# A change to a kernel

A Trainium2 kernel in raw Bass. Each change is traced through the code before it is run; then its result is given, and at the end why.

## The inputs

From the reference program:

~~~python
kernel_name = 'mk_gnn_resnorm_d2_gnn_r8_4ca959'
~~~

The reference program's inputs, by name, type and shape:

~~~text
x: float32 [1250, 512]
src: int32 [40000]
dst: int32 [40000]
edge_attr_64: float32 [40000, 64]
L0_gnn_ln1_g: float32 [512]
L0_gnn_ln1_b: float32 [512]
L0_gnn_Wl: float32 [512, 512]
L0_gnn_Wr: float32 [512, 512]
L0_gnn_att: float32 [8, 64]
L0_gnn_gat_bias: float32 [512]
L0_gnn_ln2_g: float32 [512]
L0_gnn_ln2_b: float32 [512]
L0_gnn_W1: float32 [512, 2048]
L0_gnn_b1: float32 [2048]
L0_gnn_W2: float32 [2048, 512]
L0_gnn_b2: float32 [512]
L1_gnn_W_e: float32 [64, 512]
L1_gnn_b_e: float32 [512]
L1_gnn_W1: float32 [512, 1024]
L1_gnn_b1: float32 [1024]
L1_gnn_g1: float32 [1024]
L1_gnn_beta1: float32 [1024]
L1_gnn_W2: float32 [1024, 512]
L1_gnn_b2: float32 [512]
L1_gnn_g2: float32 [512]
L1_gnn_beta2: float32 [512]
L1_gnn_eps: float32 []
~~~

## The kernel

This version passes the check below. Parts that the changes do not touch are left out, as marked.

~~~python
from contextlib import ExitStack
import numpy as np
import concourse.bass as bass
from concourse import mybir
P = 128
N, D, E = 1250, 512, 40000
H = 8
C = D // H
FC = D // P
ED = 64
F1 = 2048
F2 = 1024
NT = (N + P - 1) // P
NP = NT * P
# ... lines 15 to 27 stand in the diff
CT = T // CH
# ... lines 29 to 35 stand in the diff
FR = mybir.dt.float32r
I32 = mybir.dt.int32
AX = mybir.AxisListType.X
def need(eng, sem, n):
    if not isinstance(n, int) or n > 0:
        eng.wait_ge(sem, n)
def gnn_kernel(nc, x, src, dst, ea, ln1_g, ln1_b, Wl, Wr, att, gat_bias, ln2_g, ln2_b, W1, b1, W2, b2,
               W_e, b_e, V1, c1, g1, beta1, V2, c2, g2, beta2, eps, out):
    with ExitStack() as ctx:
        def sem(name):
            return ctx.enter_context(nc.semaphore(name))
        def dram(name, shape, dt=F32):
# ... lines 48 to 54 stand in the diff
            t = nc.alloc_sbuf_tensor_at(name, shape, dt, offset=region[0])
            region[0] += (size + 31) // 32 * 32
            return t
        base = [17408]
        ident = put(base, "ident", [P, P])
        iota = put(base, "iota", [P, P])
        iota_i = put(base, "iota_i", [P, P], I32)
        ones = put(base, "ones", [P, P])
        x_sb = put(base, "x_sb", [P, NT, D])
        acc = put(base, "acc", [P, NT, RW])
        e_all = put(base, "e_all", [P, T * H])
        drel = put(base, "drel", [P, T])
        src_idx = put(base, "src_idx", [P, T], I32)
# ... lines 68 to 73 stand in the diff
               ("beta1", beta1, F2 // P), ("c2", c2, FC), ("g2", g2, FC), ("beta2", beta2, FC))
        NPAR = sum(k for _, _, k in PAR)
# ... lines 76 to 78 left out
        for name, _, k in PAR:
            par_at[name] = (at, at + k)
# ... lines 81 to 87 stand in the diff
        shift_dn, shift_up = put(base, "shift_dn", [P, P]), put(base, "shift_up", [P, P])
        stats = put(base, "stats", [P, NT, 6])
# ... lines 90 to 97 left out
        ring = [lo]
        gat = put(ring, "gat", [P, UN, RW])
# ... lines 100 to 127 stand in the diff
        ngb = put(rs, "ngb", [P, NG])
# ... lines 129 to 142 stand in the diff
        perm = fwd
        permk = bwd
        rowbuf = put(rb, "rowbuf", [1, 6, P])
        rw = [hi]
# ... lines 147 to 150 left out
        lnz = put(rh, "lnz", [P, 2, D])
        assert rh[0] <= hi, (rh[0], hi)
# ... lines 153 to 181 stand in the diff
        block = ctx.enter_context(nc.Block())
        @block.sync
        def _(sp):
            sp.dma_start(dst_i[0:125, :], dst.rearrange("(p f) -> p f", p=125)).then_inc(S["dst_in"], 16)
            sp.wait_ge(S["cst"], 1)
            for t in range(NT):
                r = P if t < NT - 1 else LAST
                sp.dma_start(x_sb[0:r, t, :], x[t * P:t * P + r, :]).then_inc(x_tile[t], 16)
            sp.dma_start(Wlr[:, 0], Wl.rearrange("(c p) n -> p c n", p=P)).then_inc(S["wqkv_in"], 16)
            sp.dma_start(Wlr[:, 1], Wr.rearrange("(c p) n -> p c n", p=P)).then_inc(S["wqkv_in"], 16)
# ... lines 192 to 210 stand in the diff
            for t in range(NT):
                sp.wait_ge(S["x2_ready"], t + 1)
                sp.dma_start(x2_tab[t * P:(t + 1) * P, :], vrow[:, t, :]).then_inc(S["x2_stored"], 16)
            for half in range(2):
                sp.dma_start(We2[half * ED:(half + 1) * ED, :], W_e[:, :]).then_inc(S["we_in"], 16)
# ... lines 216 to 223 stand in the diff
            with sp.Fori(1, Q) as q:
                edge_features(q)
            sp.wait_ge(S["acc2_done"], NG)
            sp.dma_start(V2_sb[:], V2.rearrange("(c p) n -> p c n", p=P)).then_inc(S["v2_in"], 16)
            for t in range(NT):
                r = P if t < NT - 1 else LAST
                sp.wait_ge(S["fin_ready"], t + 1)
# ... lines 231 to 234 left out
        def _(pool):
# ... lines 236 to 247 left out
            g.memset(shift_up[:], 1.0).then_inc(S["cst"], 1)
            pool.wait_ge(S["cst"], 12)
            for m, off in ((ident, 0), (shift_dn, H), (shift_up, -H)):
                g.affine_select(out=m[:], in_=m[:], compare_op=ALU.is_equal, fill=0.0, base=off,
                                pattern=[[-1, P]], channel_multiplier=1).then_inc(S["cst"], 1)
            for t_, a in ((att_bc, att.rearrange("h c -> (h c)")), (gb_bc, gat_bias), (b2_bc, b2), (be_bc, b_e)):
# ... lines 254 to 270 stand in the diff
            gather(0, "a", xl_tab, RW, S["z_ready"])
            with pool.Fori(1, Q) as q:
                gather(q, "a", xl_tab, RW, S["z_ready"])
            pool.wait_ge(S["z_ready"], T)
# ... lines 275 to 282 left out
        def _(act):
            a = nc.scalar
            for name, v, _ in PAR:
                r0, r1 = par_at[name]
                act.dma_start(par_row[r0:r1, :], v.rearrange("(c p) -> c p", p=P)).then_inc(S["par_in"], 16)
            act.dma_start(src_pad[0:E].rearrange("(p f) -> p f", p=16),
                          src.rearrange("(p f) -> p f", p=16)).then_inc(S["pad_in"], 16)
            act.dma_start(dst_pad[0:E].rearrange("(p f) -> p f", p=16),
                          dst.rearrange("(p f) -> p f", p=16)).then_inc(S["pad_in"], 16)
# ... lines 292 to 304 stand in the diff
            def affine_T(t, bank, mm, gcol, bcol, ready):
# ... lines 306 to 309 left out
                i.then_inc(ready, 1)
            ln_root(S["ln1"], 3)
            act.wait_ge(S["par_ready"], 1)
            for t in range(NT + 1):
                if t < NT:
                    affine_T(t, t % 2, S["ztT"], ln1gc, ln1bc, S["hT_ready"])
                if t > 0:
# ... lines 317 to 320 left out
                    a.copy(xl_sb[:, u % 2, 0:D], ps[:, 2 + u % 2, :]).then_inc(S["xl_cp"], 1)
                    act.wait_ge(S["xr_mm"], u + 1)
                    if u == NT - 1:
                        act.wait_ge(S["cst"], 3)
# ... lines 325 to 351 stand in the diff
            for t in range(NT):
                affine_T(t, t % 2, S["z2T"], ln2gc, ln2bc, S["h2T_ready"])
            n = 0
            for ch in range(3):
# ... lines 356 to 358 left out
                for f in range(F1 // P):
                    act.wait_ge(S["f1_mm"], n + 1)
                    a.activation(hid[:, f, 0:w], ps[:, 2 + n % 2, 0:w], ACT.Gelu,
# ... lines 362 to 379 stand in the diff
                messages(q, False, False)
            messages(Q - 1, False, True)
            for t in range(NT):
                act.wait_ge(S["hhT_p"], t + 1)
                a.copy(hT[:, :, t * P:(t + 1) * P], ps[:, t % 2, :].rearrange("p (c n) -> p c n", c=FC)).then_inc(S["hhT_ready"], 1)
# ... lines 385 to 414 left out
        def _(dve):
            v = nc.vector
            count = [0]
            def link(ins):
                count[0] += 1
                ins.then_inc(S["dvec"], 1)
                dve.wait_ge(S["dvec"], count[0])
            v.memset(ones[:], 1.0).then_inc(S["cstv"], 1)
            dve.wait_ge(S["cst"], 9)
# ... lines 424 to 426 left out
            dve.wait_ge(S["dst_in"], 16)
            link(v.tensor_copy(dst_f[0:125, :], dst_i[0:125, :]))
# ... lines 429 to 446 stand in the diff
                                 gexc.unsqueeze(1).broadcast_to([1, NG, NT]), ALU.is_ge))
            link(v.tensor_tensor(gprod[:], gcmp[:], db.unsqueeze(1).broadcast_to([1, NG, NT]), ALU.mult))
# ... lines 449 to 465 stand in the diff
                for t in range(NT):
# ... lines 467 to 479 left out
            for t in range(NT + 2):
# ... lines 481 to 484 left out
                if t >= 2:
# ... lines 486 to 493 left out
                    if u == NT - 1:
                        dve.wait_ge(S["cst"], 3)
                    link(v.tensor_copy(xr_hi[:, u, D:RW], srow[:, 0, :]))
# ... lines 497 to 504 stand in the diff
            dve.wait_ge(S["listT"], 2)
# ... lines 506 to 510 left out
            v.tensor_copy(by_tile(src_idx), from_lists(1)).then_inc(S["lists_ready"], 1)
            link(v.tensor_copy(by_tile(dcol), from_lists(0)))
            link(v.scalar_tensor_tensor(by_tile(drel), ngb_t, -float(P), by_tile(dcol), ALU.mult, ALU.add))
# ... lines 514 to 559 stand in the diff
            link(v.tensor_copy(cols[:, 0:1], KX[:, 0:1]))
            link(v.tensor_copy(cols[:, 1:2], KX[:, CL - 1:CL]))
            link(v.tensor_tensor(cols[:, 2:3], cols[:, 0:1], cols[:, 1:2], ALU.is_equal))
            v.memset(rowbuf[:], 0.0).then_inc(S["colp"], 1)
# ... lines 564 to 588 left out
                v.tensor_copy(cols[:, k0 + 4:k0 + 5], ps[:, 2, 0:1]).then_inc(S["carry_c"], 1)
# ... lines 590 to 592 left out
            v.tensor_tensor(X[:], X[:], bwd[:], ALU.subtract).then_inc(S["m_ready"], 1)
# ... lines 594 to 658 left out
            for t in range(NT):
# ... lines 660 to 665 stand in the diff
                    dve.wait_ge(gath["d"][u], 16 * q + 16)
                    dve.wait_ge(S["tw_done"], i + 1)
                    need(dve, S["m2_ready"], i - 3)
                    v.tensor_tensor(zbuf[:, u % 4, 0:D], gat[:, u, 0:D], ps[:, 4 + u % 2, :], ALU.add).then_inc(S["t_ready"], 1)
                    if u % TPG == 1 and not (first and h == 0):
                        add_sums(G - 1, 1 - h, ps[:, 2 * (1 - h), :], D, S["acc2_done"], S["ag2_done"])
# ... lines 672 to 677 stand in the diff
            with dve.Fori(1, Q - 1) as q:
# ... lines 679 to 711 left out
        def _(pe):
            tm = nc.tensor
            pe.wait_ge(S["cnt_ready"], 1)
# ... lines 715 to 721 stand in the diff
            def transpose_rows(o, i):
                for c in range(FC):
                    m = tm.transpose(o[:, c * P:(c + 1) * P], i[:, c * P:(c + 1) * P], ident[:])
                return m
# ... lines 726 to 743 left out
            for j in range(2):
                pe.wait_ge(S["lists_f"], j + 1)
                pe.wait_ge(S["hT_ready"], NT)
                for k in range(TPG):
# ... lines 748 to 757 stand in the diff
                    pe.wait_ge(S["ot_ready"], G + 1)
                need(pe, S["z_ready"], i - 1)
                k = u % TPG
                w = onehotT[:, h, k * P:(k + 1) * P]
                for part, tab in enumerate((xr_hi, xr_lo)):
                    m = tm.matmul(ps[:, u % 2, :], w, tab[:, bass.ds(n, 1), 0:D], start=(part == 0), stop=(part == 1))
# ... lines 764 to 799 stand in the diff
            pe.wait_ge(S["xl_dve"], NT)
            pe.wait_ge(S["cstv"], 3)
# ... lines 802 to 805 left out
            phase_a(0, True, False)
# ... lines 807 to 819 stand in the diff
            for way in range(2):
                shift = shift_dn if way == 0 else shift_up
                k0 = 3 + 6 * way
                pe.wait_ge(S["colp"], 1 + way)
                tm.matmul(ps[:, 0, 2 * way:2 * way + 1], shift[:], cols[:, 1 - way:2 - way], start=True, stop=True).then_inc(S["colp_p"], 1)
                pe.wait_ge(S["colp"], 2 + way)
# ... lines 826 to 832 left out
            for b in range(6):
                if b >= 4:
                    pe.wait_ge(S["ex_back"], b - 3)
                for k in range(min(4, CT - 4 * b)):
                    m = tm.transpose(ps[:, b % 4, k * P:(k + 1) * P], X[:, (4 * b + k) * P:(4 * b + k + 1) * P], ident[:])
                m.then_inc(S["exT"], 1)
            def sum_by_dst(q, first, last):
# ... lines 840 to 846 stand in the diff
                    tm.matmul(o[:, 0:D], onehot[:, h, k, :], zbuf[:, u, 0:D], start=(k == 0), stop=(k == TPG - 1))
                    tm.matmul(o[:, D:RW], onehot[:, h, k, :], e_all[:, bass.ds(i * H, H)], start=(k == 0),
                              stop=(k == TPG - 1)).then_inc(S["agg_done"], 1)
            pe.wait_ge(S["ex_back"], 6)
# ... lines 851 to 863 left out
            for ch in range(3):
# ... lines 865 to 873 left out
                for t in range(4 * ch, 4 * ch + w // P):
                    if t >= 2:
                        pe.wait_ge(S["u_ready"], t - 1)
                    for f in range(F1 // P):
                        if t == 4 * ch:
                            pe.wait_ge(S["hid_ready"], ch * (F1 // P) + f + 1)
                        m = tm.matmul(ps[:, 4 + t % 2, :], hid[:, f, (t - 4 * ch) * P:(t - 4 * ch + 1) * P], W2_sb[:, f, :],
# ... lines 881 to 903 stand in the diff
                          stop=(k == TPG - 1)).then_inc(S["ag2_done"], 1)
            def phase_d(q, first, last):
                for u in range(UN):
# ... lines 907 to 909 left out
                    if not (last and u >= UN - 2):
# ... lines 911 to 917 stand in the diff
            edge_project(1, 1, 0, 0)
# ... lines 919 to 922 left out
            pe.wait_ge(S["acc2_done"], NG)
# ... lines 924 to 985 left out
~~~

## The check

Each version is built for the chip and then run in the instruction-level simulator with its race detector on. The run must end, and the outputs must be finite and agree with the reference within bounds. A version can fail by a data race, a semaphore race, a deadlock, NaN or inf, wrong values, a read of memory that it has not written, or a refusal by the build. The simulator fills memory that was never written with NaN and refuses most reads of bytes that still belong to an earlier tile.

## Change 1, to the kernel above

~~~diff
--- before.py
+++ after.py
@@ -15,13 +15,16 @@
 LAST = N - (NT - 1) * P
 TPG = 4
 GE = TPG * P
-NG = (E + NT * (GE - 1)) // GE
+NC = (E + GE - 1) // GE + 1
+NG = NC - 1 + NT - 1
 NG += NG % 2
 T = NG * TPG
 UN = 2 * TPG
 Q = NG // 2
 RW = D + H
-EP = E + GE
+EP = NC * GE
+NPAD = EP - E
+PADP = max(d for d in range(1, P + 1) if NPAD % d == 0)
 PAD_DST = 4000
 KEY = 4096
 CH = P // H
@@ -29,7 +32,7 @@
 CL = CT * P
 BIG = 1.0e30
 LN_EPS = 1e-5
-MAXK = (E + GE - 1) // GE + 1
+SPLIT = 3
 ALU = mybir.AluOpType
 ACT = mybir.ActivationFunctionType
 F32 = mybir.dt.float32
@@ -48,7 +51,7 @@
             return nc.dram_tensor(name, shape, dt).ap()
         src_pad, dst_pad = dram("src_pad", [EP], I32), dram("dst_pad", [EP], I32)
         ea_pad = dram("ea_pad", [EP, ED])
-        grp_dst, grp_src = dram("grp_dst", [NG, GE], I32), dram("grp_src", [NG, GE], I32)
+        e_scr = dram("e_scr", [2 * H, T * P])
         xl_tab, x2_tab = dram("xl_tab", [NP, RW]), dram("x2_tab", [NP, D])
         def put(region, name, shape, dt=F32):
             size = int(np.prod(shape[1:])) * 4
@@ -68,6 +71,7 @@
         key = put(base, "key", [P, T])
         ng_i = put(base, "ng_i", [1, NG], I32)
         s_i = put(base, "s_i", [1, NG], I32)
+        chunk_i = put(base, "chunk_i", [NG, 1], I32)
         idx_stage = put(base, "idx_stage", [P, UN], I32)
         PAR = (("ln1_g", ln1_g, FC), ("ln1_b", ln1_b, FC), ("att", att.rearrange("h c -> (h c)"), FC),
                ("ln2_g", ln2_g, FC), ("ln2_b", ln2_b, FC), ("b1", b1, F1 // P), ("c1", c1, F2 // P), ("g1", g1, F2 // P),
@@ -81,7 +85,9 @@
             at += k
         (ln1gc, ln1bc, attc, ln2gc, ln2bc, b1c, c1c, g1c, be1c, c2c, g2c, be2c) = (
             par[:, lo_:hi_] for lo_, hi_ in par_at.values())
-        attblk = put(base, "attblk", [P, FC, 2])
+        att_parts = put(base, "att_parts", [P, FC * 2 * H], FR)
+        att_full = put(base, "att_full", [P, FC * 2 * H])
+        att8 = put(base, "att8", [P, 2, FC])
         epsc = put(base, "epsc", [P, 1])
         att_bc = put(base, "att_bc", [P, D])
         gb_bc, b2_bc, be_bc = (put(base, n, [P, D]) for n in ("gb_bc", "b2_bc", "be_bc"))
@@ -100,28 +106,29 @@
         onehot = put(ring, "onehot", [P, 2, TPG, P])
         onehotT = put(ring, "onehotT", [P, 2, GE], FR)
         zbuf = put(ring, "zbuf", [P, UN, RW])
-        zrel = put(ring, "zrel", [P, 2, D])
-        slin = put(ring, "slin", [P, 2, TPG, H])
-        ea_g = put(ring, "ea_g", [P, 2, TPG * ED])
-        eaT = put(ring, "eaT", [P, 2, 2, P])
-        We2 = put(ring, "We2", [P, D])
+        est = put(ring, "est", [2 * H, 2, GE])
         hi = ring[0]
         ra = [hi]
         xr_hi = put(ra, "xr_hi", [P, NT, RW], FR)
         xr_lo = put(ra, "xr_lo", [P, NT, RW], FR)
         ra_end = ra[0]
+        rz = [ra_end]
         Wlr = put(ra, "Wlr", [P, 2, FC, D])
         zt = put(ra, "zt", [P, 2, D])
+        zr_hi = put(rz, "zr_hi", [P, 2, SPLIT, 2 * P], FR)
+        zr_lo = put(rz, "zr_lo", [P, 2, SPLIT, 2 * P], FR)
+        zr_full = put(rz, "zr_full", [P, 2, FC - SPLIT, 2 * P])
         rs = [lo]
         dst_i = put(rs, "dst_i", [P, E // 125], I32)
         dst_f = put(rs, "dst_f", [P, E // 125])
+        rl = [rs[0]]
         cmp = put(rs, "cmp", [P, NT, E // 125])
         bounds_i = put(rs, "bounds_i", [P, 16], I32)
         bounds = put(rs, "bounds", [P, 16])
         cnt = put(rs, "cnt", [P, 16])
         iotaK_i, iotaK = put(rs, "iotaK_i", [1, P], I32), put(rs, "iotaK", [1, P])
         rows = put(rs, "rows", [1, 12, 16])
-        kcmp = put(rs, "kcmp", [1, NT, MAXK])
+        kcmp = put(rs, "kcmp", [1, NT, NC - 1])
         gcmp = put(rs, "gcmp", [1, NG, NT])
         gprod = put(rs, "gprod", [1, NG, NT])
         ngf, sf = put(rs, "ngf", [1, NG]), put(rs, "sf", [1, NG])
@@ -129,14 +136,13 @@
         xl_sb = put(rs, "xl_sb", [P, 2, RW])
         prod = put(rs, "prod", [P, 2, D])
         srow = put(rs, "srow", [P, 2, H])
-        pads_i = put(rs, "pads_i", [4, GE // 4], I32)
-        padz_i = put(rs, "padz_i", [4, GE // 4], I32)
-        padz = put(rs, "padz", [P, GE * ED // P])
-        rl = [rs[0]]
+        pads_i = put(rs, "pads_i", [4, NPAD // 4], I32)
+        padz_i = put(rs, "padz_i", [4, NPAD // 4], I32)
+        padz = put(rs, "padz", [PADP, NPAD * ED // PADP])
         lst_i = put(rl, "lst_i", [NG, 2, GE], I32)
         lst_f = put(rl, "lst_f", [NG, 2, GE])
         dcol = put(rl, "dcol", [P, T])
-        assert rl[0] <= hi, (rl[0], hi)
+        assert max(rl[0], rs[0]) <= hi, (rl[0], rs[0], hi)
         rb = [hi]
         X, KX, fwd, bwd = (put(rb, n, [P, CL]) for n in ("X", "KX", "fwd", "bwd"))
         pen = put(rb, "pen", [P, CL + 16])
@@ -153,29 +159,36 @@
         vrow = put([lo], "vrow", [P, NT, D])
         rv = [hi]
         V1_sb = put(rv, "V1_sb", [P, FC, F2])
+        rd = [rv[0]]
         uT = put(rv, "uT", [P, F2 // P, NP])
+        ea_g = put(rd, "ea_g", [P, 2, TPG * ED])
+        ea_hl = put(rd, "ea_hl", [P, 2, TPG, 2 * ED], FR)
+        eaT = put(rd, "eaT", [P, 2, GE], FR)
+        We2 = put(rd, "We2", [P, D])
+        We_hi, We_lo = put(rd, "We_hi", [P, D], FR), put(rd, "We_lo", [P, D], FR)
         rv2 = [lo]
         yT = put(rv2, "yT", [P, FC, NP])
         fin = put(rv2, "fin", [P, 2, D])
         V2_sb = put(rv2, "V2_sb", [P, F2 // P, D])
         assert rv2[0] <= hi, (rv2[0], hi)
-        end = max(r[0] for r in (ra, rb, rw, rv))
+        end = max(r[0] for r in (ra, rz, rb, rw, rv, rd))
         assert end <= 229344, (lo, hi, end)
         ps = ctx.enter_context(nc.psum_tensor("ps", [P, 8, D], F32))
         psf = ps[:].rearrange("p b n -> p (b n)")
         ps_row = [psf[:, 2 * s * D:2 * s * D + RW] for s in range(2)]
-        names = """x_in dst_in wqkv_in par_in bc_in pad_in cst cstv cnt_ready rp_ready tab_ready ngb_ready lists_written
+        names = """dst_in wqkv_in par_in bc_in pad_in cst cstv cnt_ready rp_ready tab_ready ngb_ready chunk_ready
         lists_in lists_f listT lists_ready ln1 zt_ready ztT hT_ready xl_mm xr_mm xl_cp xr_cp xl_dve xr_dve
-        ot_p ot_ready o_ready xr_done z_ready t_done relu_done a_done e_done
-        perm_ready xk_p xk_ready pen_ready chain colp_p colp rowp rowv carry_p carry carry_c m_ready ex_ready exT ex_back
+        ot_p ot_ready o_ready xr_done z_ready t_done hi_ready lo_ready sc_done e_out slin_ready es_loaded
+        perm_ready xk_p k_ready xs_ready pen_ready chain colp_p colp rowp rowv carry_p carry carry_c m_ready ex_ready exT ex_back
         o2_ready msg_ready agg_done acc_done x1_ready w_in ln2 z2_ready z2T h2T_ready f1_mm hid_ready f2_mm u_ready
-        x2_ready x2_stored we_in v2_in ea_p ea_ready tw_done t_ready m2_ready o3_ready ag2_done acc2_done v_in hhT_p hhT_ready
+        x2_ready x2_stored we_in We_ready v2_in ea_hi ea_split ea_p ea_ready tw_done t_ready m2_ready o3_ready ag2_done acc2_done v_in hhT_p hhT_ready
         u_mm u_cp bn1 bn1s sT_ready y_mm y_cp bn2 bn2s yT_ready yb_p v_ready ln4 fin_ready
         gate dvec par_T par_ready""".split()
         S = {n: sem(n) for n in names}
         gath = {ph: [sem(f"gath_{ph}{i}") for i in range(UN)] for ph in "acd"}
         staged = {ph: sem(f"staged_{ph}") for ph in "acd"}
         ea_in = [sem(f"ea_in{i}") for i in range(2)]
+        est_stored = [sem(f"est_stored{i}") for i in range(2)]
         xl_stored = [sem(f"xl_stored{i}") for i in range(2)]
         out_stored = [sem(f"out_stored{i}") for i in range(2)]
         x_tile = [sem(f"x_tile{t}") for t in range(NT)]
@@ -192,19 +205,22 @@
             k = 320
             sp.dma_start(ea_pad[0:E, :].rearrange("(a b) c -> a (b c)", a=k),
                          ea.rearrange("(a b) c -> a (b c)", a=k)).then_inc(S["pad_in"], 16)
-            sp.wait_ge(S["tab_ready"], 1)
-            sp.wait_ge(S["pad_in"], 6 * 16)
-            with sp.Fori(0, NG) as g:
-                s = sp.value_load(s_i[0:1, bass.ds(g, 1)], min_val=0, max_val=E)
-                sp.dma_start(grp_dst[bass.ds(g, 1), :],
-                             dst_pad[bass.ds(s, GE)].rearrange("(a n) -> a n", a=1)).then_inc(S["lists_written"], 16)
-            sp.wait_ge(S["lists_written"], 2 * NG * 16)
-            sp.dma_start(lst_i[:, 0, :], grp_dst[:, :]).then_inc(S["lists_in"], 16)
-            sp.dma_start(lst_i[:, 1, :], grp_src[:, :]).then_inc(S["lists_in"], 16)
             for t in range(NT):
                 sp.wait_ge(S["xl_cp"], t + 1)
                 sp.wait_ge(S["xl_dve"], t + 1)
                 sp.dma_start(xl_tab[t * P:(t + 1) * P, :], xl_sb[:, t % 2, :]).then_inc(xl_stored[t % 2], 16)
+            def store_scores(q):
+                for h in range(2):
+                    sp.wait_ge(S["e_out"], 2 * q + h + 1)
+                    sp.dma_start(e_scr[:, bass.ds((2 * q + h) * GE, GE)], est[:, h, :]).then_inc(est_stored[h], 16)
+            store_scores(0)
+            with sp.Fori(1, Q) as q:
+                store_scores(q)
+            for half in est_stored:
+                sp.wait_ge(half, Q * 16)
+            sp.wait_ge(S["sc_done"], T // 2)
+            for j in range(CH):
+                sp.dma_start(X[j * H:(j + 1) * H, :], e_scr[0:H, j * CL:(j + 1) * CL]).then_inc(S["es_loaded"], 16)
             sp.wait_ge(S["ex_back"], 6)
             sp.dma_start(W1_sb[:], W1.rearrange("(c p) n -> p c n", p=P)).then_inc(S["w_in"], 16)
             sp.dma_start(W2_sb[:], W2.rearrange("(c p) n -> p c n", p=P)).then_inc(S["w_in"], 16)
@@ -216,8 +232,8 @@
             sp.dma_start(V1_sb[:], V1.rearrange("(c p) n -> p c n", p=P)).then_inc(S["v_in"], 16)
             def edge_features(q):
                 for h in range(2):
-                    need(sp, S["ea_p"], 2 * q + h - 1)
-                    s = sp.value_load(s_i[0:1, bass.ds(2 * q + h, 1)], min_val=0, max_val=E)
+                    need(sp, S["ea_split"], 2 * q + h - 1)
+                    s = sp.value_load(s_i[0:1, bass.ds(2 * q + h, 1)], min_val=0, max_val=EP - GE)
                     sp.dma_start(ea_g[:, h, :].rearrange("p (k c) -> p k c", k=TPG),
                                  ea_pad[bass.ds(s, GE), :].rearrange("(k p) c -> p k c", p=P)).then_inc(ea_in[h], 16)
             edge_features(0)
@@ -254,17 +270,24 @@
                 g.dma_start(t_[:], a.partition_broadcast(P)).then_inc(S["bc_in"], 16)
             g.dma_start(epsc[:], eps.partition_broadcast(P)).then_inc(S["bc_in"], 16)
             def gather(q, ph, table, width, consumed):
-                for h in range(2):
-                    need(pool, consumed, UN * q + TPG * h + TPG - UN)
-                    g.tensor_copy(idx_stage[:, TPG * h:TPG * (h + 1)],
-                                  src_idx[:, bass.ds(UN * q + TPG * h, TPG)]).then_inc(staged[ph], 1)
-                    pool.wait_ge(staged[ph], 2 * q + h + 1)
+                for m in range(UN // 2):
+                    need(pool, consumed, UN * q + 2 * m + 2 - UN)
+                    g.tensor_copy(idx_stage[:, 2 * m:2 * m + 2],
+                                  src_idx[:, bass.ds(UN * q + 2 * m, 2)]).then_inc(staged[ph], 1)
+                    pool.wait_ge(staged[ph], UN // 2 * q + m + 1)
                     pool.sem_inc(S["gate"], 1)
-                    for k in range(TPG * h, TPG * (h + 1)):
+                    for k in range(2 * m, 2 * m + 2):
                         g.indirect_dma_start(
                             out=gat[:, k, 0:width], out_offset=None, in_=table[:, :],
                             in_offset=bass.IndirectOffsetOnAxis(ap=idx_stage[:, k:k + 1], axis=0),
                         ).then_inc(gath[ph][k], 16)
+            pool.wait_ge(S["chunk_ready"], 1)
+            pool.wait_ge(S["pad_in"], 6 * 16)
+            for j, lst in enumerate((dst_pad, src_pad)):
+                g.indirect_dma_start(
+                    out=lst_i[:, j, :], out_offset=None, in_=lst.rearrange("(c n) -> c n", n=GE),
+                    in_offset=bass.IndirectOffsetOnAxis(ap=chunk_i[:, 0:1], axis=0),
+                ).then_inc(S["lists_in"], 16)
             pool.wait_ge(S["lists_ready"], 2)
             for half in xl_stored:
                 pool.wait_ge(half, NT // 2 * 16)
@@ -292,13 +315,7 @@
             act.wait_ge(S["cst"], 9)
             act.dma_start(dst_pad[E:EP].rearrange("(p f) -> p f", p=4), pads_i[:]).then_inc(S["pad_in"], 16)
             act.dma_start(src_pad[E:EP].rearrange("(p f) -> p f", p=4), padz_i[:]).then_inc(S["pad_in"], 16)
-            act.dma_start(ea_pad[E:EP, :].rearrange("(p f) c -> p (f c)", p=P), padz[:]).then_inc(S["pad_in"], 16)
-            act.wait_ge(S["tab_ready"], 1)
-            act.wait_ge(S["pad_in"], 6 * 16)
-            with act.Fori(0, NG) as g:
-                s = act.value_load(s_i[0:1, bass.ds(g, 1)], min_val=0, max_val=E)
-                act.dma_start(grp_src[bass.ds(g, 1), :],
-                              src_pad[bass.ds(s, GE)].rearrange("(a n) -> a n", a=1)).then_inc(S["lists_written"], 16)
+            act.dma_start(ea_pad[E:EP, :].rearrange("(p f) c -> p (f c)", p=PADP), padz[:]).then_inc(S["pad_in"], 16)
             def ln_root(ready, n):
                 act.wait_ge(ready, n)
                 a.activation(rstd[:], rstd[:], ACT.Sqrt).then_inc(ready, 1)
@@ -325,27 +342,40 @@
                     a.copy(xr_hi[:, u, 0:D], ps[:, 4 + u % 2, :]).then_inc(S["xr_cp"], 1)
             def transposed_onehot(G, h):
                 act.wait_ge(S["ot_p"], G + 1)
-                need(act, S["a_done"], TPG * (G - 2) + TPG)
-                a.copy(onehotT[:, h, :], ps[:, 4, :]).then_inc(S["ot_ready"], 1)
+                need(act, S["xr_done"], TPG * (G - 2) + TPG)
+                a.copy(onehotT[:, h, :], ps[:, 6, :]).then_inc(S["ot_ready"], 1)
+            def scores_out(G, h):
+                act.wait_ge(S["sc_done"], 2 * G + 2)
+                if not isinstance(G, int) or G >= 2:
+                    act.wait_ge(est_stored[h], 8 * (G - h))
+                a.copy(est[:, h, :], ps[0:2 * H, 7, :]).then_inc(S["e_out"], 1)
             def rectify(q, first, last):
                 for u in range(UN):
                     i, G, h = UN * q + u, 2 * q + u // TPG, u // TPG
-                    if u % TPG == 1 and not (last and h == 1):
+                    if u % TPG == 0 and not (last and h == 1):
                         transposed_onehot(G + 1, 1 - h)
                     act.wait_ge(S["t_done"], i + 1)
-                    need(act, S["a_done"], i - 1)
-                    a.activation(zrel[:, u % 2, :], ps[:, 2 + u % 2, :], ACT.Relu).then_inc(S["relu_done"], 1)
+                    m, w = (u // 2) % 2, u % 2
+                    need(act, S["sc_done"], 4 * q + u // 2 - 1)
+                    z = ps[:, 2 + u % 4, :].rearrange("p (c n) -> p c n", c=FC)
+                    a.activation(zr_hi[:, m, :, w * P:(w + 1) * P], z[:, 0:SPLIT], ACT.Relu)
+                    a.activation(zr_full[:, m, :, w * P:(w + 1) * P], z[:, SPLIT:FC], ACT.Relu).then_inc(S["hi_ready"], 1)
+                    if u % TPG == 2 and not (first and h == 0):
+                        scores_out(G - 1, 1 - h)
             transposed_onehot(0, 0)
             rectify(0, True, False)
             with act.Fori(1, Q - 1) as q:
                 rectify(q, False, False)
             rectify(Q - 1, False, True)
+            scores_out(NG - 1, 1)
+            for half in est_stored:
+                act.wait_ge(half, Q * 16)
+            for j in range(CH):
+                act.dma_start(pen[j * H:(j + 1) * H, 0:CL], e_scr[H:2 * H, j * CL:(j + 1) * CL]).then_inc(S["es_loaded"], 16)
             for b in range(6):
                 w = min(4, CT - 4 * b) * P
-                act.wait_ge(S["xk_p"], 2 * b + 1)
-                a.copy(X[:, b * D:b * D + w], ps[:, (2 * b) % 8, 0:w]).then_inc(S["xk_ready"], 1)
                 act.wait_ge(S["xk_p"], 2 * b + 2)
-                a.copy(KX[:, b * D:b * D + w], ps[:, (2 * b + 1) % 8, 0:w]).then_inc(S["xk_ready"], 1)
+                a.copy(KX[:, b * D:b * D + w], ps[:, (2 * b + 1) % 8, 0:w]).then_inc(S["k_ready"], 1)
             act.wait_ge(S["m_ready"], 1)
             a.activation(X[:], X[:], ACT.Exp).then_inc(S["ex_ready"], 1)
             ln_root(S["ln2"], 3)
@@ -362,18 +392,28 @@
                                  bias=b1c[:, f:f + 1]).then_inc(S["hid_ready"], 1)
                     n += 1
             ln_root(S["ln2"], 7)
+            def edge_hi(G, h):
+                act.wait_ge(ea_in[h], 16 * (G // 2) + 16 if isinstance(G, int) else 8 * (G - h) + 16)
+                need(act, S["ea_p"], G - 1)
+                a.copy(ea_hl[:, h, :, 0:ED], ea_g[:, h, :].rearrange("p (k c) -> p k c", k=TPG)).then_inc(S["ea_hi"], 1)
             def edge_T(G, h):
                 act.wait_ge(S["ea_p"], G + 1)
                 need(act, S["tw_done"], TPG * (G - 2) + TPG)
-                a.copy(eaT[:, h, :, :].rearrange("p a b -> p (a b)"), ps[:, 6, 0:2 * P]).then_inc(S["ea_ready"], 1)
+                a.copy(eaT[:, h, :], ps[:, 6, :]).then_inc(S["ea_ready"], 1)
             def messages(q, first, last):
                 for u in range(UN):
                     i, G, h = UN * q + u, 2 * q + u // TPG, u // TPG
                     if u % TPG == 1 and not (last and h == 1):
                         edge_T(G + 1, 1 - h)
+                    if u % TPG == 3 and not last:
+                        edge_hi(G + 2, h)
                     act.wait_ge(S["t_ready"], i + 1)
                     need(act, S["ag2_done"], i - 3)
                     a.activation(zbuf[:, 4 + u % 4, 0:D], zbuf[:, u % 4, 0:D], ACT.Relu).then_inc(S["m2_ready"], 1)
+            act.wait_ge(S["we_in"], 32)
+            a.copy(We_hi[:], We2[:]).then_inc(S["We_ready"], 1)
+            edge_hi(0, 0)
+            edge_hi(1, 1)
             edge_T(0, 0)
             messages(0, True, False)
             with act.Fori(1, Q - 1) as q:
@@ -429,18 +469,22 @@
             link(v.tensor_tensor(cmp[0:125], dst_f[0:125, :].unsqueeze(1).broadcast_to([125, NT, E // 125]),
                                  bounds[0:125, 0:NT].unsqueeze(2).broadcast_to([125, NT, E // 125]), ALU.is_lt))
             v.tensor_reduce(cnt[0:125, 0:NT], cmp[0:125], AX, ALU.add).then_inc(S["cnt_ready"], 1)
-            rp, cn, kn, ginc, gexc, bs, db, zr = (rows[:, j, 0:NT] for j in range(8))
+            rp, cn, kn, ginc, gexc, bs, db, zr, first, final = (rows[:, j, 0:NT] for j in range(10))
             link(v.memset(rows[:], 0.0))
             dve.wait_ge(S["rp_ready"], 1)
             link(v.tensor_copy(rp, ps[0:1, 7, 0:NT]))
             link(v.memset(rows[:, 0, NT:NT + 1], float(E)))
             link(v.tensor_tensor(cn, rows[:, 0, 1:NT + 1], rp, ALU.subtract))
-            link(v.tensor_tensor(kcmp[:], cn.unsqueeze(2).broadcast_to([1, NT, MAXK]),
-                                 iotaK[:, 0:MAXK].unsqueeze(1).broadcast_to([1, NT, MAXK]), ALU.is_gt))
-            link(v.tensor_reduce(kn, kcmp[:], AX, ALU.add))
+            for edge, op, o in ((rp, ALU.is_ge, first), (rows[:, 0, 1:NT + 1], ALU.is_gt, final)):
+                link(v.tensor_tensor(kcmp[:], edge.unsqueeze(2).broadcast_to([1, NT, NC - 1]),
+                                     iotaK[:, 1:NC].unsqueeze(1).broadcast_to([1, NT, NC - 1]), op))
+                link(v.tensor_reduce(o, kcmp[:], AX, ALU.add))
+            link(v.tensor_scalar(cn, cn, 0.0, None, ALU.is_gt))
+            link(v.scalar_tensor_tensor(kn, first, -1.0, final, ALU.mult, ALU.add))
+            link(v.scalar_tensor_tensor(kn, kn, 1.0, cn, ALU.add, ALU.mult))
             link(v.tensor_tensor_scan(ginc, kn, zr, 0.0, ALU.add, ALU.add))
             link(v.tensor_tensor(gexc, ginc, kn, ALU.subtract))
-            link(v.scalar_tensor_tensor(bs, gexc, -float(GE), rp, ALU.mult, ALU.add))
+            link(v.scalar_tensor_tensor(bs, gexc, -1.0, first, ALU.mult, ALU.add))
             link(v.tensor_copy(rows[:, 6, 0:1], rows[:, 5, 0:1]))
             link(v.tensor_tensor(rows[:, 6, 1:NT], rows[:, 5, 1:NT], rows[:, 5, 0:NT - 1], ALU.subtract))
             link(v.tensor_tensor(gcmp[:], iota[0:1, 0:NG].unsqueeze(2).broadcast_to([1, NG, NT]),
@@ -449,17 +493,25 @@
             link(v.tensor_reduce(ngf[:], gcmp[:], AX, ALU.add))
             link(v.tensor_scalar(ngf[:], ngf[:], -1.0, None, ALU.add))
             link(v.tensor_reduce(sf[:], gprod[:], AX, ALU.add))
-            link(v.tensor_tensor(sf[:], sf[:], iotaK[:, 0:NG], ALU.add))
-            link(v.tensor_scalar(sf[:], sf[:], float(E), None, ALU.min))
-            link(v.tensor_copy(ng_i[:], ngf[:]))
-            v.tensor_copy(s_i[:], sf[:]).then_inc(S["tab_ready"], 1)
+            link(v.tensor_tensor(sf[:], sf[:], iota[0:1, 0:NG], ALU.add))
+            link(v.tensor_scalar(sf[:], sf[:], float(NC - 1), None, ALU.min))
+            v.tensor_copy(ng_i[:], ngf[:])
+            v.tensor_scalar(s_i[:], sf[:], float(GE), None, ALU.mult).then_inc(S["tab_ready"], 1)
+            dve.wait_ge(S["ngb_ready"], 1)
+            v.tensor_copy(chunk_i[:], ps[0:NG, 6, NG:NG + 1]).then_inc(S["chunk_ready"], 1)
+            link(v.tensor_copy(ngb[:], ps[:, 6, 0:NG]))
             dve.wait_ge(S["par_T"], 1)
             v.tensor_copy(par[:], ps[:, 7, P:P + NPAR]).then_inc(S["par_ready"], 1)
             dve.wait_ge(S["par_ready"], 1)
-            link(v.memset(attblk[:], 0.0))
+            link(v.memset(att_parts[:].bitcast(F32), 0.0))
+            link(v.memset(att_full[:], 0.0))
+            link(v.tensor_scalar(att8[:, 0, :], attc, 0.8, None, ALU.mult))
             for i in range(2):
-                v.tensor_scalar(attblk[i * C:(i + 1) * C, :, i], attc[i * C:(i + 1) * C, :], 0.8, None,
-                                ALU.mult).then_inc(S["cstv"], 1)
+                r, d = slice(i * C, (i + 1) * C), 2 * H + 2
+                v.tensor_copy(att_full[r, i::d], att8[r, 0, :])
+                link(v.tensor_copy(att_parts[r, i::d][:, 0:FC], att8[r, 0, :]))
+                v.tensor_tensor(att_parts[r, H + i::d], att8[r, 0, :], att_parts[r, i::d][:, 0:FC].bitcast(F32),
+                                ALU.subtract).then_inc(S["cstv"], 1)
             dve.wait_ge(S["bc_in"], 5 * 16)
             link(v.tensor_scalar(att_bc[:], att_bc[:], 0.2, None, ALU.mult))
             def ln_stats(srcs, lnsem, n0, waits=None):
@@ -497,8 +549,6 @@
                     v.tensor_tensor(xr_lo[:, u, D:RW], srow[:, 0, :], xr_hi[:, u, D:RW].bitcast(F32), ALU.subtract)
                     v.tensor_tensor(xr_lo[:, u, 0:D], ps[:, 4 + u % 2, :], xr_hi[:, u, 0:D].bitcast(F32),
                                     ALU.subtract).then_inc(S["xr_dve"], 1)
-            dve.wait_ge(S["ngb_ready"], 1)
-            link(v.tensor_copy(ngb[:], ps[:, 6, 0:NG]))
             dve.wait_ge(S["lists_in"], 32)
             for j in range(2):
                 v.tensor_copy(lst_f[:, j, :], lst_i[:, j, :]).then_inc(S["lists_f"], 1)
@@ -514,46 +564,59 @@
             link(v.scalar_tensor_tensor(by_tile(key), ngb_t, float(KEY), by_tile(dcol), ALU.mult, ALU.add))
             link(v.tensor_scalar(key[:], key[:], 1.0, None, ALU.add))
             v.memset(cols[:], 0.0).then_inc(S["lists_ready"], 1)
+            def build_onehot_tile(G, h, k, ready):
+                v.tensor_scalar(onehot[:, h, k, :], iota[:], drel[:, bass.ds(TPG * G + k, 1)], None,
+                                ALU.is_equal).then_inc(ready, 1)
             def build_onehot(G, h, ready):
                 for k in range(TPG):
-                    i = v.tensor_scalar(onehot[:, h, k, :], iota[:], drel[:, bass.ds(TPG * G + k, 1)], None, ALU.is_equal)
-                i.then_inc(ready, 1)
-            def scores_out(G, h):
-                dve.wait_ge(S["a_done"], TPG * G + TPG)
-                v.tensor_tensor(
-                    e_all[:, bass.ds(G * TPG * H, TPG * H)].rearrange("p (k h) -> p k h", k=TPG),
-                    ps[:, 5 + h, 0:TPG * H].rearrange("p (k h) -> p k h", k=TPG),
-                    slin[:, h], ALU.add).then_inc(S["e_done"], 1)
+                    build_onehot_tile(G, h, k, ready)
+            def rest(i, u):
+                dve.wait_ge(S["hi_ready"], i + 1)
+                m, w = (u // 2) % 2, u % 2
+                z = ps[:, 2 + u % 4, 0:SPLIT * P].rearrange("p (c n) -> p c n", c=SPLIT)
+                v.scalar_tensor_tensor(zr_lo[:, m, :, w * P:(w + 1) * P], z, 0.0,
+                                       zr_hi[:, m, :, w * P:(w + 1) * P].bitcast(F32), ALU.max, ALU.subtract
+                                       ).then_inc(S["lo_ready"], 1)
             def sum_rows(q, first, last):
                 for u in range(UN):
                     i, G, h = UN * q + u, 2 * q + u // TPG, u // TPG
                     dve.wait_ge(S["xr_done"], i + 1)
                     dve.wait_ge(gath["a"][u], 16 * q + 16)
                     need(dve, S["t_done"], i - UN + 1)
-                    if u % TPG == TPG - 1:
-                        need(dve, S["e_done"], G - 1)
-                        v.tensor_copy(slin[:, h], gat[:, TPG * h:TPG * (h + 1), D:RW])
+                    if u % 2:
+                        v.tensor_copy(e_all[:, bass.ds((i - 1) * H, 2 * H)].rearrange("p (k h) -> p k h", k=2),
+                                      gat[:, u - 1:u + 1, D:RW]).then_inc(S["slin_ready"], 1)
                     v.tensor_tensor(zbuf[:, u, 0:D], gat[:, u, 0:D], ps[:, u % 2, :], ALU.add).then_inc(S["z_ready"], 1)
-                    if u % TPG == 1 and not (first and h == 0):
-                        scores_out(G - 1, 1 - h)
-                    if u % TPG == 2 and not last:
-                        dve.wait_ge(S["ot_p"], G + 1)
-                        build_onehot(G + 2, h, S["o_ready"])
+                    if not (first and u < 2):
+                        rest(i - 2, (u - 2) % UN)
+                    if not last:
+                        need(dve, S["ot_p"], G + 1)
+                        build_onehot_tile(G + 2, h, u % TPG, S["o_ready"])
             build_onehot(0, 0, S["o_ready"])
             build_onehot(1, 1, S["o_ready"])
             sum_rows(0, True, False)
             with dve.Fori(1, Q - 1) as q:
                 sum_rows(q, False, False)
             sum_rows(Q - 1, False, True)
-            scores_out(NG - 1, 1)
-            dve.wait_ge(S["e_done"], NG)
+            rest(T - 2, UN - 2)
+            rest(T - 1, UN - 1)
+            dve.wait_ge(S["slin_ready"], T // 2)
+            dve.wait_ge(S["sc_done"], T // 2)
             v.tensor_copy(perm[:].rearrange("p (b j h) -> p b j h", b=CT, j=CH),
                           e_all[:].rearrange("p (j b h) -> p b j h", j=CH, b=CT)).then_inc(S["perm_ready"], 1)
             for b in range(CT):
                 i = v.tensor_copy(permk[:, b * P:(b + 1) * P].rearrange("p (j h) -> p j h", j=CH),
                                   key[:].rearrange("p (j b) -> p b j", b=CT)[:, b, :].unsqueeze(2).broadcast_to([P, CH, H]))
             i.then_inc(S["perm_ready"], 1)
-            dve.wait_ge(S["xk_ready"], 12)
+            dve.wait_ge(S["es_loaded"], 2 * CH * 16)
+            link(v.tensor_tensor(X[:], X[:], pen[:, 0:CL], ALU.add))
+            for b in range(6):
+                w = min(4, CT - 4 * b) * P
+                dve.wait_ge(S["xk_p"], 2 * b + 1)
+                v.tensor_tensor(X[:, b * D:b * D + w], X[:, b * D:b * D + w], ps[:, (2 * b) % 8, 0:w],
+                                ALU.add).then_inc(S["xs_ready"], 1)
+            dve.wait_ge(S["xs_ready"], 6)
+            dve.wait_ge(S["k_ready"], 6)
             link(v.memset(pen[:], 0.0))
             link(v.tensor_tensor(pen[:, 1:CL], KX[:, 1:CL], KX[:, 0:CL - 1], ALU.not_equal))
             link(v.tensor_scalar(pen[:, 1:CL], pen[:, 1:CL], -BIG, None, ALU.mult))
@@ -660,6 +723,10 @@
                 v.tensor_tensor(vrow[:, t, :], x_sb[:, t, :], be_bc[:], ALU.add).then_inc(S["x2_ready"], 1)
             link(v.tensor_scalar(cols[:, 15:16], epsc[:], 1.0, None, ALU.add))
             link(v.tensor_scalar(acc[:, :, 0:D], x_sb[:], cols[:, 15:16], None, ALU.mult))
+            def edge_rest(G, h):
+                dve.wait_ge(S["ea_hi"], G + 1)
+                v.tensor_tensor(ea_hl[:, h, :, ED:2 * ED], ea_g[:, h, :].rearrange("p (k c) -> p k c", k=TPG),
+                                ea_hl[:, h, :, 0:ED].bitcast(F32), ALU.subtract).then_inc(S["ea_split"], 1)
             def edge_sum(q, first, last):
                 for u in range(UN):
                     i, G, h = UN * q + u, 2 * q + u // TPG, u // TPG
@@ -672,6 +739,12 @@
                     if u % TPG == 2 and not (last and h == 1):
                         need(dve, S["ag2_done"], TPG * G)
                         build_onehot(G + 1, 1 - h, S["o3_ready"])
+                    if u % TPG == 3 and not last:
+                        edge_rest(G + 2, h)
+            dve.wait_ge(S["We_ready"], 1)
+            v.tensor_tensor(We_lo[:], We2[:], We_hi[:].bitcast(F32), ALU.subtract).then_inc(S["We_ready"], 1)
+            edge_rest(0, 0)
+            edge_rest(1, 1)
             dve.wait_ge(S["x2_stored"], NT * 16)
             build_onehot(0, 0, S["o3_ready"])
             edge_sum(0, True, False)
@@ -715,7 +788,8 @@
             pe.wait_ge(S["cstv"], 1)
             tm.matmul(ps[0:1, 7, 0:NT], ones[0:125, 0:1], cnt[0:125, 0:NT], start=True, stop=True).then_inc(S["rp_ready"], 1)
             pe.wait_ge(S["tab_ready"], 1)
-            tm.matmul(ps[:, 6, 0:NG], ones[0:1, :], ngf[:], start=True, stop=True).then_inc(S["ngb_ready"], 1)
+            tm.matmul(ps[:, 6, 0:NG], ones[0:1, :], ngf[:], start=True, stop=True)
+            tm.matmul(ps[0:NG, 6, NG:NG + 1], sf[:], ones[0:1, 0:1], start=True, stop=True).then_inc(S["ngb_ready"], 1)
             pe.wait_ge(S["cst"], 15)
             pe.wait_ge(S["par_in"], 16 * len(PAR))
             tm.transpose(ps[:, 7, P:P + NPAR], par_row[:], ident[0:NPAR, 0:NPAR]).then_inc(S["par_T"], 1)
@@ -748,10 +822,10 @@
                     m = tm.transpose(ps[:, j, k * NG:(k + 1) * NG], lst_f[:, j, k * P:(k + 1) * P], ident[0:NG, 0:NG])
                 m.then_inc(S["listT"], 1)
             def onehot_T(G, h):
-                pe.wait_ge(S["o_ready"], G + 1)
+                pe.wait_ge(S["o_ready"], TPG * G + TPG)
                 need(pe, S["ot_ready"], G)
                 for k in range(TPG):
-                    m = tm.transpose(ps[:, 4, k * P:(k + 1) * P], onehot[:, h, k, :], ident[:])
+                    m = tm.transpose(ps[:, 6, k * P:(k + 1) * P], onehot[:, h, k, :], ident[:])
                 m.then_inc(S["ot_p"], 1)
             def dst_rows(i, G, u, h, n):
                 if u % TPG == 0:
@@ -764,36 +838,37 @@
                 m.then_inc(S["xr_done"], 1)
             def z_T(i, u):
                 pe.wait_ge(S["z_ready"], i + 1)
-                need(pe, S["relu_done"], i - 1)
-                transpose_rows(ps[:, 2 + u % 2, :], zbuf[:, u, :]).then_inc(S["t_done"], 1)
-            def scores(i, u, G, h, n):
-                pe.wait_ge(S["relu_done"], i + 1)
-                if u % TPG == 0:
-                    need(pe, S["e_done"], G - 1)
-                k = u % TPG
-                o = ps[:, 5 + h, k * H:(k + 1) * H]
-                for part, tab in enumerate((xr_hi, xr_lo)):
-                    tm.matmul(o, onehotT[:, h, k * P:(k + 1) * P], tab[:, bass.ds(n, 1), D:RW], start=(part == 0), stop=False)
+                need(pe, S["lo_ready"], i - 3)
+                transpose_rows(ps[:, 2 + u % 4, :], zbuf[:, u, :]).then_inc(S["t_done"], 1)
+            def scores(m, G, pair):
+                pe.wait_ge(S["lo_ready"], 2 * m + 2)
+                if pair % 2 == 0:
+                    need(pe, S["e_out"], G)
+                o = ps[0:2 * H, 7, (pair % 2) * 2 * P:(pair % 2 + 1) * 2 * P]
                 for c in range(FC):
-                    m = tm.matmul(o[:, 2 * c:2 * c + 2], zrel[:, u % 2, c * P:(c + 1) * P], attblk[:, c, :],
-                                  start=False, stop=(c == FC - 1))
-                m.then_inc(S["a_done"], 1)
+                    w = slice(c * 2 * H, (c + 1) * 2 * H)
+                    if c < SPLIT:
+                        tm.matmul(o, att_parts[:, w], zr_hi[:, pair % 2, c, :], start=(c == 0), stop=False)
+                        i = tm.matmul(o, att_parts[:, w], zr_lo[:, pair % 2, c, :], start=False, stop=(c == FC - 1))
+                    else:
+                        i = tm.matmul(o, att_full[:, w], zr_full[:, pair % 2, c - SPLIT, :], start=(c == 0),
+                                      stop=(c == FC - 1))
+                i.then_inc(S["sc_done"], 1)
             def tile_of(G):
                 return pe.value_load(ng_i[0:1, bass.ds(G, 1)], min_val=0, max_val=NT - 1)
             def phase_a(q, first, last):
-                n = [None if first else tile_of(2 * q - 1), tile_of(2 * q), tile_of(2 * q + 1),
-                     None if last else tile_of(2 * q + 2)]
+                n = [tile_of(2 * q), tile_of(2 * q + 1), None if last else tile_of(2 * q + 2)]
                 for u in range(UN):
                     i, G, h = UN * q + u, 2 * q + u // TPG, u // TPG
-                    if u % TPG == 1 and not (last and h == 1):
+                    if u % TPG == 0 and not (last and h == 1):
                         onehot_T(G + 1, 1 - h)
                     z_T(i, u)
-                    if not (first and u == 0):
-                        w = (u - 1) % UN
-                        scores(i - 1, w, 2 * q + (u - 1) // TPG, w // TPG, n[1 + (u - 1) // TPG])
                     if not (last and u >= UN - 2):
                         w = u + 2
-                        dst_rows(i + 2, 2 * q + w // TPG, w % UN, (w % UN) // TPG, n[1 + w // TPG])
+                        dst_rows(i + 2, 2 * q + w // TPG, w % UN, (w % UN) // TPG, n[w // TPG])
+                    if u % 2 and not (first and u == 1):
+                        pair = (u - 3) // 2
+                        scores(4 * q + pair, 2 * q + pair // 2, pair % 4)
             pe.wait_ge(S["lists_ready"], 2)
             pe.wait_ge(S["xr_dve"], NT)
             pe.wait_ge(S["xr_cp"], NT)
@@ -807,13 +882,13 @@
             with pe.Fori(1, Q - 1) as q:
                 phase_a(q, False, False)
             phase_a(Q - 1, False, True)
-            scores(T - 1, UN - 1, NG - 1, 1, tile_of(NG - 1))
+            scores(T // 2 - 1, NG - 1, 3)
             pe.wait_ge(S["perm_ready"], 2)
             for b in range(6):
                 for j, t_ in enumerate((perm, permk)):
                     bank = (2 * b + j) % 8
-                    if 2 * b + j >= 8:
-                        pe.wait_ge(S["xk_ready"], 2 * b + j - 7)
+                    if b >= 4:
+                        pe.wait_ge(S["xs_ready" if j == 0 else "k_ready"], b - 3)
                     for k in range(min(4, CT - 4 * b)):
                         m = tm.transpose(ps[:, bank, k * P:(k + 1) * P], t_[:, (4 * b + k) * P:(4 * b + k + 1) * P], ident[:])
                     m.then_inc(S["xk_p"], 1)
@@ -840,7 +915,7 @@
                 for u in range(UN):
                     i, G, h, k = UN * q + u, 2 * q + u // TPG, u // TPG, u % TPG
                     if k == 0:
-                        pe.wait_ge(S["o2_ready"], G + 1)
+                        pe.wait_ge(S["o2_ready"], TPG * G + TPG)
                         need(pe, S["acc_done"], G - 1)
                     pe.wait_ge(S["msg_ready"], i + 1)
                     o = ps_row[h]
@@ -881,23 +956,23 @@
                                       start=(f == 0), stop=(f == F1 // P - 1))
                     m.then_inc(S["f2_mm"], 1)
             def edge_T(G, h):
-                pe.wait_ge(ea_in[h], 16 * (G // 2) + 16 if isinstance(G, int) else 8 * (G - h) + 16)
+                pe.wait_ge(S["ea_split"], G + 1)
                 need(pe, S["ea_ready"], G)
-                for k in range(2):
-                    m = tm.transpose(ps[:, 6, k * P:(k + 1) * P], ea_g[:, h, k * P:(k + 1) * P], ident[:])
+                for k in range(TPG):
+                    m = tm.transpose(ps[:, 6, k * P:(k + 1) * P], ea_hl[:, h, k, :].bitcast(F32), ident[:])
                 m.then_inc(S["ea_p"], 1)
             def edge_project(i, u, G, h):
                 k = u % TPG
                 if k == 0:
                     pe.wait_ge(S["ea_ready"], G + 1)
                 need(pe, S["t_ready"], i - 1)
-                r = (k % 2) * ED
-                tm.matmul(ps[:, 4 + u % 2, :], eaT[r:r + ED, h, k // 2, :], We2[r:r + ED, :], start=True,
-                          stop=True).then_inc(S["tw_done"], 1)
+                for part, tab in enumerate((We_hi, We_lo)):
+                    m = tm.matmul(ps[:, 4 + u % 2, :], eaT[:, h, k * P:(k + 1) * P], tab[:], start=(part == 0), stop=(part == 1))
+                m.then_inc(S["tw_done"], 1)
             def sum_messages(i, u, G, h):
                 k = u % TPG
                 if k == 0:
-                    pe.wait_ge(S["o3_ready"], G + 1)
+                    pe.wait_ge(S["o3_ready"], TPG * G + TPG)
                     need(pe, S["acc2_done"], G - 1)
                 pe.wait_ge(S["m2_ready"], i + 1)
                 tm.matmul(ps[:, 2 * h, :], onehot[:, h, k, :], zbuf[:, 4 + u % 4, 0:D], start=(k == 0),
@@ -911,7 +986,7 @@
                         w = u + 2
                         edge_project(i + 2, w % UN, 2 * q + w // TPG, (w % UN) // TPG)
                     sum_messages(i, u, G, h)
-            pe.wait_ge(S["we_in"], 32)
+            pe.wait_ge(S["We_ready"], 2)
             pe.wait_ge(S["u_ready"], NT)
             edge_T(0, 0)
             edge_project(0, 0, 0, 0)
~~~

### Trace

1. Hunks in order:
- Constants: NC, NG, EP=NC*GE, NPAD, PADP, SPLIT.
- DRAM: `e_scr` replaces `grp_dst`/`grp_src`.
- Base and ring: `chunk_i`, `att_parts`, `att_full`, `att8` and `est` are added; `zrel`, `slin` and `attblk` go.
- Regions: `zr_*` alias `Wlr`, the list tiles alias `cmp`, the edge buffers alias `uT`.
- Semaphores: new names and the pair `est_stored`.
- SP: list loops go; score stores and X loads come.
- Pool: gathers work by twos; an indirect list load is added.
- ACT: rectify, `scores_out`, pen loads, KX copies, `edge_hi`.
- DVE: chunk table, attention parts, `rest`, X sums, `edge_rest`.
- PE: PSUM banks are remapped (0-1 rows, 2-5 z, 6 one-hot, 7 scores); scores go by pairs; the edge projection is split.

2. Constants. ceil(40000/512)=79, so NC=80, NG=79+9=88, T=352, Q=44, CT=22, CL=2816. EP=40960, NPAD=960, PADP=120. `pads_i` is [4,240] and `padz` [120,512]; both fit their DMA views. `iotaK[:, 1:NC]` has 79 entries, matching `kcmp`.

3. Chunk table. Does `first`/`final` give the right groups? Old code compared counts against `iotaK`, so it holds k*512. Then `first`=floor(rp/512), `final`=ceil(end/512)-1, and `kn`=final-first+1 where cn>0. Totals reach at most 79+9=88. Groups after the last are clamped at chunk 79, all padding, starting at 40448=EP-GE. Edges of another tile get `drel` outside 0..127 and their own key. The table is sound.

4. Space. The ring is 16640+4096+4096+16640+4096=45568 bytes. `rs` sums to 40896, `rv2` to 40960; both are under `hi`. The lists take 2560..12160, inside `cmp` (2560..15360), which is dead at `chunk_ready`. `est` begins at 41472, past `rs`. `zr_*` run from 41600 to 55936 past `hi`, over `Wlr`, whose matmuls precede phase A through `xr_dve`/`xr_cp`.

5. List load. Pool waits `chunk_ready` 1 and `pad_in` 96 (six DMAs of 16). Two gathers raise `lists_in` to 32, which DVE awaits. PE needs only `tab_ready` for the chunk column, so no cycle forms.

6. Attention parts. Step 18 places column c*16+2c+i, the head of feature c*128+p. Four positions exist for each start (0,18,36,54; 9,27,45,63). Dropping the xr linear term adds a constant per destination, which softmax cancels. The memset through `.bitcast(F32)` of an FR tile is a builder matter: the Trainium skill does not say.

7. Phase A waits. First trip: PE at u=0 runs `onehot_T(1,1)`, needing `o_ready` 8, supplied before the loop. ACT rectify of pair p needs `sc_done` p-1; PE issues pair p-2 at the odd trip of pair p-1. Middle trip, group G: `scores(2G)` at i=4G+3 needs `e_out` G, given by ACT at 4G+2 after `sc_done` 2G, supplied at 4G+1. z_T(i) needs `lo_ready` i-3, so item i-4 has left bank 2+u%4. Gathers await both z of a pair, the odd one following the `e_all` copy on DVE. No stall appears.

8. Score stores. `est[h]` is rewritten after `est_stored[h]` reaches 8*(G-h), 16 for each earlier store of that half. Each half has its own semaphore, and one store of it is in flight. The last `scores_out(87,1)` waits `sc_done` 176 and `est_stored[1]` 688.

9. X loads. Row j*8+h, column b*128+p is edge j*CL+b*128+p, the same as `e_scr[h, j*CL+...]`. X, pen, perm and permk overlay xr and zr; all writers wait for `sc_done` 176, which PE raises after its last read. `es_loaded` 512 is 32 DMAs. These regions are ordered.

10. Does anything hold bank 7 until its last scores are copied out? The reader is ACT: `a.copy(est[:, h, :], ps[0:2 * H, 7, :]).then_inc(S["e_out"], 1)`, for G=87 issued after `sc_done` 176. PE's next work after `scores(T // 2 - 1, NG - 1, 3)` is `pe.wait_ge(S["perm_ready"], 2)` and then transposes into `bank = (2 * b + j) % 8`. For b=3, j=1 that is bank 7, four full 128-column blocks on all partitions, including 0..15.

11. Which waits precede that write? The guard is `if b >= 4:`, so b=3 has none. `perm_ready` comes from DVE, which waits `slin_ready` 176 and `sc_done` 176, neither of which follows ACT's copy. PE's last `e_out` wait was for pair 174, group 87: `e_out` ≥ 87, covering groups 0..86 only. The 88th increment is awaited on SP alone, and SP leads to X through `es_loaded`, which DVE awaits after raising `perm_ready`. `k_ready`/`xs_ready` reach PE only from b=4.

12. So ACT's read of bank 7 and PE's transpose into it both hang from `sc_done` 176 with no edge between them. ACT may also sit on `est_stored[1]`, a DMA receipt. The Trainium skill's PSUM page says the hardware does not arbitrate two engines on one bank and quadrant; it raises a collision. In the old code PE's path went through `e_done` NG on DVE, the bank's reader, and that wait went with the removed block.

13. Other banks at that point: 0-1 were read before the last `z_ready`, 2-5 before `lo_ready` 352, 6 before `ot_ready` 88. Each was awaited by PE or lies behind DVE's own order. Only bank 7 is open.

14. Edge phase. `ea_g` is refilled after `ea_split` G-1, `ea_hl` after `ea_p` G-1, and `We_ready` 2 covers both halves of We. The hi and lo rows against duplicated We rows give the full product. `o2_ready` and `o3_ready` waits now count four per group, matching `build_onehot`.

15. Weighing: one fault stands, and the missing edge exists on every schedule, even if the DVE permutation usually gives ACT time. The race detector should report ACT's final scores read of PSUM bank 7 against PE's key transpose for b=3. Values might survive, but the access is unordered. The lesser risk is a build refusal over the FR memset, which no printed line supports.

Verdict before the run: it fails with a data race (chance of passing: 9 in 100).

### Result

The version failed with a data race.

~~~text
PsumBankConflict: PSUM bank conflict (core 0): PE WRITE(ps) and the earlier Activation READ(ps) both use PSUM bank 7, partitions 0-31, and nothing orders them: the earlier instruction is Activation instruction #958 and engine PE is only synchronized with Activation instructions through #957.
Prior Instruction I-1081 : ACT TensorCopy wait:S[est_stored1]>=688 out=[dt.float32@est_88_set+512:[[1024, 16], [1, 512]]] in=[dt.float32@ps_set+3584:[[4096, 16], [1, 512]]]  update:S[e_out]++1
Current Instruction I-4074 :  PE Matmult out=[dt.float32@ps_set+3584:[[4096, 128], [1, 128]]] in=[dt.float32@ident_49_set:[[128, 128], [1, 128]], dt.float32@bwd_123_set+1536:[[2816, 128], [1, 128]]] start_tensor_calc=True stop_tensor_calc=True is_transpose=True tile_size=(128, 128) tile_position=(0, 0) 
~~~

## Trying a fix

Steps 11 and 12 found this fault. Activation #958 is the last `scores_out` copy, with `est_stored1` at 688, and PE's transpose from `bwd` at offset 1536 is `permk` for b=3. Engine PE knows Activation only through #957, so it needs `e_out` at NG.

~~~diff
--- before.py
+++ after.py
@@ -884,4 +884,5 @@
             phase_a(Q - 1, False, True)
             scores(T // 2 - 1, NG - 1, 3)
+            pe.wait_ge(S["e_out"], NG)
             pe.wait_ge(S["perm_ready"], 2)
             for b in range(6):
~~~

`scores_out` raises `e_out` once for each of 88 groups, so the wait for NG puts ACT's final scores read of bank 7 before every key transpose. That copy needs only `sc_done` 176, already issued by PE, and earlier SP stores, so no cycle forms. No space changes. The remaining risk is a later fault or wrong values in the edge phase, which the first run never reached. Chance of passing: 83 in 100.

The patched version passed the check.

The check passed, so the race is gone in the simulator; the patched version was not run on a chip. It cures the fault by waiting for the read itself, through a count that ACT already raises. It gives up any overlap of that copy with the transposes into banks 0 to 6 for b=0 to b=3. By the code, placing the wait just before the b=3, j=1 transposes would keep it; that placement was not run.

## Why change 1 failed

The Trainium skill's page "PSUM — Partial Sum Buffer" gives the rule: two engines may not be on one bank and quadrant at once, reads included. Before the change `dve.wait_ge(S["e_done"], NG)` stood ahead of `perm_ready`. A chip is harmed if the two overlap (not run); the DVE permutation may keep them apart in time but does not order them.

The trace in hindsight. Steps 10 to 12 decided the case and hold, except that step 12 calls DVE the bank's reader: in the old code DVE read the scores from banks 5 and 6 (`ps[:, 5 + h, 0:TPG * H]`), not from bank 7. Recounting gives NG 88, T 352, Q 44, 45568 and 40896 bytes, 41472 for `est`, 688, and 174 as the last pair that waits for `e_out`.

The patched version settles the doubt in step 6 over the memset through `.bitcast(F32)`: it builds and the check passes. Its pass also supports step 13, since no other bank needed a new wait, and steps 7 to 9 on the score loop and stores. Step 3 inferred the contents of `iotaK` from old code rather than a printed line; the pass bears it out.

To carry over. When the evacuation of a result from PSUM moves to another engine or bank, check that the next access of that bank and quadrant by a different engine, read or write, is ordered after the last evacuation, directly or through other waits, since the old ordering may have run through the former reader's own wait.
